# A change to a kernel

A Trainium2 kernel in Tile for eight cores. Each change is traced through the code before it is run; then its result is given, and at the end why.

## The reference

~~~python
import numpy as np
import jax
import jax.numpy as jnp
def _softmax(x, axis=-1):
    return jax.nn.softmax(x, axis=axis)
def _gelu(x):
    return jax.nn.gelu(x, approximate=True)
def _silu(x):
    return jax.nn.silu(x)
def _sigmoid(x):
    return jax.nn.sigmoid(x)
def _layernorm(x, axis=-1, eps=1e-5):
    m = jnp.mean(x, axis=axis, keepdims=True)
    v = jnp.var(x, axis=axis, keepdims=True)
    return (x - m) / jnp.sqrt(v + eps)
def _scatter_add(tgt, idx, src, axis=0):
    return tgt.at[idx].add(src)
def _segment_sum(src, seg, n):
    return jax.ops.segment_sum(src, seg, n)
kernel_name = 'mk_conv_preact_d1_conv_nchw768_fd60a1'
def setup_float32(seed: int = 0):
    np.random.seed(seed)
    _w = jnp.asarray
    def _rec_inputs():
        import jax
        import jax.numpy as jnp
        _gk = jax.random.key(0)
        x = -0.0001538 + 1 * jax.random.normal(jax.random.fold_in(_gk, 1), (8, 768, 32, 32), jnp.float32)
        return x
    x = _rec_inputs()
    def _L0_conv_setup():
        import jax, jax.numpy as jnp
        import numpy as np
        N_HEADS = 12
        D_EMBED = 768
        D_HEAD = D_EMBED // N_HEADS
        key = jax.random.key(0)
        k1, k2, k3, k4, k5 = jax.random.split(key, 5)
        b, c, h, w = (8, D_EMBED, 32, 32)
        scale = 1.0 / np.sqrt(D_EMBED)
        return {'x': jax.random.normal(k1, (b, c, h, w), dtype=jnp.float32), 'in_proj_w': jax.random.normal(k2, (3 * D_EMBED, D_EMBED), dtype=jnp.float32) * scale, 'in_proj_b': jax.random.normal(k3, (3 * D_EMBED,), dtype=jnp.float32) * 0.02, 'out_proj_w': jax.random.normal(k4, (D_EMBED, D_EMBED), dtype=jnp.float32) * scale, 'out_proj_b': jax.random.normal(k5, (D_EMBED,), dtype=jnp.float32) * 0.02}
    _L0_conv_all = _L0_conv_setup()
    _L0_conv_in = {k: v for k, v in _L0_conv_all.items() if k in ('in_proj_w', 'in_proj_b', 'out_proj_w', 'out_proj_b', )}
    del _L0_conv_all
    return {
        "x": x,
        "L0_conv_in_proj_w": _L0_conv_in["in_proj_w"],
        "L0_conv_in_proj_b": _L0_conv_in["in_proj_b"],
        "L0_conv_out_proj_w": _L0_conv_in["out_proj_w"],
        "L0_conv_out_proj_b": _L0_conv_in["out_proj_b"],
    }
def reference_float32(x, L0_conv_in_proj_w, L0_conv_in_proj_b, L0_conv_out_proj_w, L0_conv_out_proj_b):
    import jax
    import jax.numpy as jnp
    def _L0_conv_ref(x, in_proj_w, in_proj_b, out_proj_w, out_proj_b):
        import jax, jax.numpy as jnp
        import numpy as np
        N_HEADS = 12
        D_EMBED = 768
        D_HEAD = D_EMBED // N_HEADS
        b, c, h, w = x.shape
        s = h * w
        xs = x.reshape(b, c, s).transpose(0, 2, 1)
        qkv = xs @ in_proj_w.T + in_proj_b
        q, k, v = jnp.split(qkv, 3, axis=-1)
        q = q.reshape(b, s, N_HEADS, D_HEAD).transpose(0, 2, 1, 3)
        k = k.reshape(b, s, N_HEADS, D_HEAD).transpose(0, 2, 1, 3)
        v = v.reshape(b, s, N_HEADS, D_HEAD).transpose(0, 2, 1, 3)
        scores = jnp.einsum('bhqd,bhkd->bhqk', q, k) / jnp.sqrt(jnp.float32(D_HEAD))
        attn = jax.nn.softmax(scores, axis=-1)
        out = jnp.einsum('bhqk,bhkd->bhqd', attn, v)
        out = out.transpose(0, 2, 1, 3).reshape(b, s, c)
        out = out @ out_proj_w.T + out_proj_b
        return out.transpose(0, 2, 1).reshape(b, c, h, w)
    def _gn(v, G=32, eps=1e-5):
        B_, C_, H_, W_ = v.shape
        g = v.reshape(B_, G, C_ // G, H_, W_)
        m = jnp.mean(g, axis=(2, 3, 4), keepdims=True)
        s = jnp.var(g, axis=(2, 3, 4), keepdims=True)
        return ((g - m) / jnp.sqrt(s + eps)).reshape(v.shape)
    def _ln_c(v, eps=1e-6):
        m = jnp.mean(v, axis=1, keepdims=True)
        s = jnp.var(v, axis=1, keepdims=True)
        return (v - m) / jnp.sqrt(s + eps)
    def _ln_t(v, eps=1e-5):
        m = jnp.mean(v, axis=-1, keepdims=True)
        s = jnp.var(v, axis=-1, keepdims=True)
        return (v - m) / jnp.sqrt(s + eps)
    def _to_tokens(v):
        B_, C_, H_, W_ = v.shape
        return v.reshape(B_, C_, H_ * W_).transpose(0, 2, 1)
    def _from_tokens(t, like):
        B_, C_, H_, W_ = like.shape
        return t.transpose(0, 2, 1).reshape(B_, C_, H_, W_)
    x = x + _L0_conv_ref(_gn(x), L0_conv_in_proj_w, L0_conv_in_proj_b, L0_conv_out_proj_w, L0_conv_out_proj_b)
    return x
_drawn_inputs = setup_float32
def setup_float32(seed=0):
    import zlib
    import numpy as np
    out = dict(_drawn_inputs(seed))
    spreads = {}
    factors = {'L0_conv_in_proj_b': 2.841, 'L0_conv_out_proj_b': 2.783}
    for name, (base, spread) in spreads.items():
        noise = np.random.default_rng([zlib.crc32(name.encode()), seed]).standard_normal(out[name].shape)
        drawn = base * np.exp(spread * noise) if base else spread * noise
        out[name] = jnp.asarray(drawn.astype(out[name].dtype))
    for name, factor in factors.items():
        out[name] = (out[name] * factor).astype(out[name].dtype)
    return out
def setup_inputs():
    return {k: jnp.asarray(v).astype(jnp.bfloat16) for k, v in setup_float32(0).items()}
def reference(**inputs):
    out = reference_float32(**{k: v.astype(jnp.float32) for k, v in inputs.items()})
    return jax.tree.map(lambda v: v.astype(jnp.bfloat16), out)
~~~

## The kernel

This version passes the check below.

~~~python
from collections import deque
import concourse.bass as bass
from concourse import mybir
from concourse.libnrt import (
    PhysicalAddress,
    get_dma_mask_from_physical,
    logical_to_physical_core_id,
)
from concourse.masks import make_identity
F32 = mybir.dt.float32
BF16 = mybir.dt.bfloat16
AF = mybir.ActivationFunctionType
ALU = mybir.AluOpType
ET = mybir.EngineType
AX = mybir.AxisListType
NB, C, S = 8, 768, 1024
NCT = 6
NH, HD = 12, 64
NHP = 6
NKT = 8
QC = 256
NQC = S // QC
NU = 4
RING = 6
EPS = 1e-5
SAFE = 2.0**60
SQ_J = (2, 4, 5)
DVE_J = (0, 1, 3)
SUM_J = ((2, 512, 1024), (4, 0, 1024), (5, 0, 1024))
NWARM = (16, 8)
ORDER = """w5 w4 a0 q41 o2 o0 q00 a1 w3 q40 b1 w2 w1 k4 b0 o1 v01 q11 q31 k5 k3 q50 q30 v11 v31 v30 k0 k1 v21 q10 q51 k2 q20 q21 v00 v20 v10 q01"""
def input_shard_spec():
    return {}
def kernel(tc, ins, outs):
    nc = tc.nc
    x_d = ins["x"]
    w_in = ins["L0_conv_in_proj_w"]
    b_in = ins["L0_conv_in_proj_b"]
    w_out = ins["L0_conv_out_proj_w"]
    b_out = ins["L0_conv_out_proj_b"]
    out = outs[0]
    const = tc.sbuf_pool(name="const", bufs=1)
    with (
        const as const,
        tc.sbuf_pool(name="pring", bufs=RING) as pring,
        tc.sbuf_pool(name="work", bufs=2) as work,
        tc.tile_pool(name="recvd", bufs=1, space=bass.MemoryType.DRAM) as dpool,
        tc.psum_pool(name="psum", bufs=4) as psum,
    ):
        xt = const.tile([128, NCT, S], BF16, name="xt")
        xn = const.tile([128, NCT, S], BF16, name="xn")
        wt = const.tile([128, NCT, 3 * C], BF16, name="wt")
        wot = const.tile([128, NHP, NCT, 128], BF16, name="wot")
        kt = const.tile([128, NHP, S], BF16, name="kt")
        raw = const.tile([128, 18, C], BF16, name="raw")
        raw_o = const.tile([128, NCT, C], BF16, name="raw_o")
        qt = const.tile([128, NHP, S], BF16, name="qt")
        va = const.tile([128, NKT, NH, HD + 1], BF16, name="va")
        ident = const.tile([128, 128], BF16, name="ident")
        gmat = const.tile([128, 128], F32, name="gmat")
        bias_b = const.tile([18, 128], BF16, name="bias_b")
        bo_b = const.tile([128, NCT], BF16, name="bo_b")
        bias = const.tile([128, 18], F32, name="bias")
        bo = const.tile([128, NCT], F32, name="bo")
        stats = const.tile([128, 2 * len(DVE_J), 6], F32, name="stats")
        mv = const.tile([128, 2], F32, name="mv")
        pst = const.tile([128, 5, 2], F32, name="pst")
        gst = const.tile([128, 2], F32, name="gst")
        gsb = const.tile([128, 2], F32, name="gsb")
        rstd = const.tile([128, 1], F32, name="rstd")
        mhalf = const.tile([128, 1], F32, name="mhalf")
        nc.vector.memset(mhalf[:], -0.5)
        nc.vector.memset(pst[:, 4, 1:2], EPS * NCT / len(DVE_J))
        nbias = const.tile([128, 1], F32, name="nbias")
        rall = const.tile([128, NQC * NHP, 4], F32, name="rall")
        pid = nc.sync.partition_id()
        x_v = x_d.rearrange("b (p j) h w -> b p j (h w)", j=NCT)
        def load_w(t, n, eng):
            eng.dma_start(out=raw[:, t : t + n, :],
                          in_=w_in[t * 128 : (t + n) * 128, :].rearrange("(t p) c -> p t c", p=128))
        def load_x(j, n, eng, reg):
            eng.dma_start(out=xt[:, j : j + n, :],
                          in_=x_v[bass.ds(reg, 1), :, j : j + n, :].rearrange("b p j s -> (b p) j s"))
        load_w(6, 1, nc.scalar)
        load_w(0, 1, nc.scalar)
        for j in range(NCT):
            load_x(j, 1, nc.sync, pid)
        nc.gpsimd.dma_start(out=bias_b[:], in_=b_in.rearrange("(t p) -> t p", p=128))
        nc.gpsimd.dma_start(out=bo_b[:], in_=b_out.rearrange("(p j) -> p j", j=NCT))
        for w in ORDER.split():
            n = int(w[1])
            if w[0] == "w":
                load_w(6 + n, 1, nc.sync)
                load_w(n, 1, nc.sync)
            elif w[0] == "a":
                load_w(12 + 3 * n, 2, nc.sync)
            elif w[0] == "b":
                load_w(14 + 3 * n, 1, nc.sync)
        nc.sync.dma_start(out=raw_o[:], in_=w_out.rearrange("(p j) c -> p j c", j=NCT))
        make_identity(nc, ident[:])
        nc.gpsimd.memset(gmat[:], 0.25 * len(DVE_J) / NCT)
        gv = gmat[:].rearrange("p (a b) -> p a b", b=4)
        nc.gpsimd.affine_select(out=gv, in_=gv, pattern=[[-4, 32], [0, 4]], compare_op=ALU.is_ge,
                                fill=0.0, base=0, channel_multiplier=1)
        nc.gpsimd.affine_select(out=gv, in_=gv, pattern=[[4, 32], [0, 4]], compare_op=ALU.is_ge,
                                fill=0.0, base=3, channel_multiplier=-1)
        nc.gpsimd.memset(va[:, :, :, HD : HD + 1], 1.0)
        nc.gpsimd.tensor_copy(bo[:], bo_b[:])
        rows = (slice(0, 64), slice(64, 128))
        sync = mybir.DependencyInfo(mybir.DependencyClass.Sync, mybir.DependencyReason.DATA)
        def mm2(ks, a, lhsT, rhs, first, last):
            yield from passes(((0, ks), (1, ks)), a, lhsT, rhs, lambda p, k: p == 0 and first(k),
                              lambda p, k: p == 1 and last(k))
        def passes(seq, a, lhsT, rhs, first, last):
            fin = []
            was = None
            for p, ks in seq:
                if was not in (None, p):
                    yield
                    n = nc.tensor.nop()
                    for m in fin:
                        tc.add_manual_dep(n.ins, m.ins.name, sync, reason="row tiles swap banks")
                was = p
                for k in ks:
                    fin = []
                    for r in range(2):
                        b = r ^ p
                        fin.append(nc.tensor.matmul(a(k, b), lhsT=lhsT(k, r, b), rhs=rhs(k, r, b),
                                                    start=first(p, k), stop=last(p, k)))
        def mm6(a, n, lhsT, rhs):
            yield from mm2(range(NCT), lambda k, b: a[:, b, 0:n], lhsT, rhs, lambda k: k == 0, lambda k: k == NCT - 1)
        def acc_tile():
            return psum.tile([128, 2, 512], F32, name="acc", tag="ps")
        def acc_tile_b():
            return psum.tile([128, 2, 1024], BF16, name="accb", tag="ps")
        def wtrans(ts, cp=None):
            a = acc_tile_b()
            n = len(ts)
            for k, t in enumerate(ts):
                rv = raw[:, t, :].rearrange("p (c j) -> p j c", j=NCT)
                for j in range(NCT):
                    for r in range(2):
                        col = (k * NCT + j) * 64
                        nc.tensor.transpose(a[:, r, col : col + 64], rv[rows[r], j, :], ident[rows[r], rows[r]])
            for k, t in enumerate(ts):
                (cp or nc.vector.tensor_copy)(
                    wt[:, :, t * 128 : (t + 1) * 128].rearrange("p j (r o) -> p r j o", r=2),
                    a[:, :, k * 384 : (k + 1) * 384].rearrange("p r (j o) -> p r j o", j=NCT))
        def wotrans(js):
            a = acc_tile_b()
            for k, j in enumerate(js):
                for hp in range(NHP):
                    for r in range(2):
                        col = (k * NHP + hp) * 64
                        nc.tensor.transpose(
                            a[:, r, col : col + 64], raw_o[rows[r], j, hp * 128 : (hp + 1) * 128], ident[rows[r], rows[r]]
                        )
            for k, j in enumerate(js):
                nc.vector.tensor_copy(
                    wot[:, :, j, :].rearrange("p h (r o) -> p r h o", r=2),
                    a[:, :, k * 384 : (k + 1) * 384].rearrange("p r (h o) -> p r h o", h=NHP))
        def proj_k(hp):
            a = acc_tile()
            yield from mm6(a, 512,
                lambda j, r, b: wt[rows[r], j, C + hp * 128 : C + (hp + 1) * 128],
                lambda j, r, b: xn[rows[r], j, b * 512 : (b + 1) * 512])
            nc.vector.tensor_scalar(kt[:, hp, :], a[:].rearrange("p b s -> p (b s)"), bias[:, 6 + hp : 7 + hp], None, ALU.add)
        def proj_q(hp, half):
            a = acc_tile()
            s0 = half * 512
            yield from mm6(a, QC,
                lambda j, r, b: wt[rows[r], j, hp * 128 : (hp + 1) * 128],
                lambda j, r, b: xn[rows[r], j, s0 + b * QC : s0 + (b + 1) * QC])
            nc.vector.tensor_scalar(qt[:, hp, s0 : s0 + 512].rearrange("p (b s) -> p b s", b=2), a[:, :, 0:QC],
                                    bias[:, hp : hp + 1], None, ALU.add)
        def proj_v(st, half):
            a = acc_tile()
            o0 = 2 * C + half * 384
            yield from mm6(a, 384,
                lambda j, r, b: xn[rows[r], j, (st + b) * 128 : (st + b + 1) * 128],
                lambda j, r, b: wt[rows[r], j, o0 : o0 + 384])
            nc.vector.tensor_copy(va[:, st : st + 2, half * 6 : half * 6 + 6, 0:HD],
                                  a[:, :, 0:384].rearrange("p b (h d) -> p b h d", d=HD))
        ptiles = {}
        def score_unit(step, u):
            c, hp = step
            if u == 0:
                ptiles[step] = pring.tile([128, NU, 2, 2 * QC], BF16, name="pt", tag="pt")
            s = psum.tile([128, 2, 512], F32, name="sc", tag="ps")
            for k in range(2):
                for h in range(2):
                    nc.tensor.matmul(
                        s[:, h, k * QC : (k + 1) * QC],
                        lhsT=kt[rows[h], hp, (2 * u + k) * 128 : (2 * u + k + 1) * 128],
                        rhs=qt[rows[h], hp, c * QC : (c + 1) * QC], start=True, stop=True)
            nc.scalar.activation(ptiles[step][:, u, :, :], s[:, :, :], AF.Exp, scale=0.125)
        o_t = {}
        def av(step):
            c, hp = step
            if c not in o_t:
                o_t[c] = work.tile([128, 2, C], BF16, name="o_t", tag="o_t", bufs=NQC)
            p = ptiles.pop(step)
            a = acc_tile()
            early = NKT - 2 if step == (NQC - 1, NHP - 1) else NKT
            k1 = [(h, k) for h in range(2) for k in range(early)]
            k2 = [(h, k) for h in range(2) for k in range(early, NKT)]
            seq = ((0, k1), (1, k1 + k2), (0, k2)) if k2 else ((0, k1), (1, k1))
            yield from passes(seq,
                lambda i, b: a[:, b, i[0] * 65 : (i[0] + 1) * 65],
                lambda i, r, b: p[rows[r], i[1] // 2, i[0], (i[1] % 2) * QC + b * 128 : (i[1] % 2) * QC + (b + 1) * 128],
                lambda i, r, b: va[rows[r], i[1], 2 * hp + i[0], :],
                lambda q, i: q == 0 and i == (0, 0), lambda q, i: q == seq[-1][0] and i == seq[-1][1][-1])
            av4 = a[:, :, 0:130].rearrange("p q (h d) -> p q h d", d=65)
            rr = rall[:, c * NHP + hp, :].rearrange("p (q h) -> p q h", q=2)
            nc.vector.reciprocal(rr, av4[:, :, :, 64])
            nc.vector.tensor_tensor(
                o_t[c][:, :, hp * 128 : (hp + 1) * 128].rearrange("p q (h d) -> p q h d", d=HD),
                av4[:, :, :, 0:64], rr.unsqueeze(3).to_broadcast([128, 2, 2, 64]), ALU.mult)
        ot_t = {}
        def otrans(c, hps):
            if c not in ot_t:
                ot_t[c] = work.tile([128, NHP, QC], BF16, name="ot_t", tag="ot_t")
            a = acc_tile_b()
            for k, hp in enumerate(hps):
                for q in range(2):
                    for r in range(2):
                        col = (k * 2 + q) * 64
                        nc.tensor.transpose(
                            a[:, r, col : col + 64], o_t[c][rows[r], q, hp * 128 : (hp + 1) * 128], ident[rows[r], rows[r]])
            for k, hp in enumerate(hps):
                for r in range(2):
                    nc.vector.tensor_scalar(
                        ot_t[c][:, hp, :].rearrange("p (q r s) -> p r q s", q=2, r=2)[:, r],
                        a[:, r, k * 128 : (k + 1) * 128].rearrange("p (q s) -> p q s", q=2),
                        bias[:, 12 + hp : 13 + hp], None, ALU.add)
        y_t = {}
        def outproj(c, jp):
            if jp == 0:
                y_t[c] = work.tile([128, NCT, QC], BF16, name="y_t", tag="y_t")
            a = acc_tile()
            yield from mm6(a, QC,
                lambda hp, r, b: wot[rows[r], hp, 2 * jp + b, :],
                lambda hp, r, b: ot_t[c][rows[r], hp, :])
            emit_y(c, jp, a)
        def outproj_early(c, hold):
            y_t[c] = work.tile([128, NCT, QC], BF16, name="y_t", tag="y_t")
            hold[:] = [acc_tile()]
            yield from outproj_part(c, hold[0], ((0, range(NHP - 1)), (1, range(NHP - 1))))
        def outproj_late(c, hold):
            yield from outproj_part(c, hold[0], ((1, (NHP - 1,)), (0, (NHP - 1,))))
            emit_y(c, 0, hold[0])
        def outproj_part(c, a, seq):
            yield from passes(seq, lambda hp, b: a[:, b, 0:QC],
                lambda hp, r, b: wot[rows[r], hp, b, :],
                lambda hp, r, b: ot_t[c][rows[r], hp, :],
                lambda p, hp: p == 0 and hp == 0, lambda p, hp: p == 0 and hp == NHP - 1)
        def emit_y(c, jp, a):
            for b in range(2):
                j = 2 * jp + b
                nc.vector.scalar_tensor_tensor(
                    y_t[c][:, j, :], a[:, b, 0:QC], bo[:, j : j + 1],
                    xt[:, j, c * QC : (c + 1) * QC], ALU.add, ALU.add)
        out_v = out.rearrange("b (p j) h w -> b p j (h w)", j=NCT)
        recv_d = dpool.tile([128, 7, NCT * QC], BF16, name="recv_d")
        raw_r = raw[:, 0:14, :].rearrange("p (r a) c -> p r (a c)", r=7)
        wt_r = wt[:].rearrange("p j o -> p (j o)")[:, 0 : 7 * NCT * QC].rearrange("p (r a) -> p r a", r=7)
        recvs = [recv_d[:], raw_r, raw_r, wt_r]
        flag = const.tile([128, 1], F32, name="flag")
        flag2 = const.tile([128, 2], F32, name="flag2")
        flags = const.tile([128, 8], F32, name="flags")
        flag_i = const.tile([1, 1], mybir.dt.int32, name="flag_i")
        ones = const.tile([128, 1], F32, name="ones")
        nc.gpsimd.memset(flags[:], 0.0)
        nc.gpsimd.memset(ones[:], 1.0)
        coll = []
        def open_collective(c):
            last = c == NQC - 1
            cm = tc.collective(replica_groups=[list(range(8))], shared_outs=[recvs[c]] + [flags[:]] * last,
                               sems=NCT + 1 if last else 1, alternate_barrier_sems=True)
            coll[:] = [cm, cm.__enter__()]
        def close_collective():
            coll[0].__exit__(None, None, None)
        def to_root(sem, src, dst, store):
            cc = coll[1]
            for arm in tc.SwitchCoreId([ET.Pool, ET.SP], n=256):
                rank = arm.logical % 8
                root_l = arm.logical - rank
                def phys(lg):
                    return logical_to_physical_core_id(lg, arm.node_id_4, trn_type="TRN2")
                if rank:
                    pa = PhysicalAddress.from_phys(phys(root_l), node_id=arm.node_id_4)
                    mask = get_dma_mask_from_physical(arm.pa.phys, pa.phys)
                    cc.remote_dma(dst[:, rank - 1, :], src, remote_sem=sem,
                                  pid=pa.pnc, routing_id=pa.rid, dma_engine_mask=mask)
                else:
                    n = sum(
                        bin(get_dma_mask_from_physical(phys(root_l + r), arm.pa.phys)).count("1")
                        for r in range(1, 8)
                    )
                    cc.wait_entry_barrier(synchronizes=[dst])
                    cc.wait_inc(sem, n, acquire=[dst])
                    store()
        def gather(c, si, j0, nj):
            y = y_t[c]
            dst = recvs[c][:, :, j0 * QC : (j0 + nj) * QC]
            def store():
                ov = out_v[:, :, j0 : j0 + nj, c * QC : (c + 1) * QC]
                nc.sync.dma_start(out=ov[0], in_=y[:, j0 : j0 + nj, :])
                for j in range(nj):
                    nc.sync.dma_start(out=ov[1:8, :, j, :].rearrange("r p s -> p r s"),
                                      in_=dst[:, :, j * QC : (j + 1) * QC])
            to_root(coll[1].sems[si], y[:, j0 : j0 + nj, :].rearrange("p j s -> p (j s)"), dst, store)
        def gather_flags():
            r = rall[:].rearrange("p a b -> p (a b)")
            nc.vector.tensor_reduce(flag2[:, 0:1], r, AX.X, ALU.max)
            nc.vector.tensor_reduce(flag2[:, 1:2], r, AX.X, ALU.min)
            nc.vector.tensor_scalar(flag2[:, 0:1], flag2[:, 0:1], SAFE, None, ALU.is_gt)
            nc.vector.tensor_scalar(flag2[:, 1:2], flag2[:, 1:2], 1.0 / SAFE, None, ALU.is_lt)
            nc.vector.tensor_tensor(flag[:], flag2[:, 0:1], flag2[:, 1:2], ALU.add)
            to_root(coll[1].sems[NCT], flag[:], flags[:].unsqueeze(2)[:, 0:7, :],
                    lambda: nc.sync.dma_start(out=flags[:, 7:8], in_=flag[:]))
        def exact():
            nc.sync.dma_start(out=raw[:], in_=w_in.rearrange("(t p) c -> p t c", p=128))
            for t in range(18):
                a = psum.tile([128, NCT, 128], BF16, name="xa", tag="ps")
                rv = raw[:, t, :].rearrange("p (c j) -> p j c", j=NCT)
                for j in range(NCT):
                    nc.tensor.transpose(a[:, j, :], rv[:, j, :], ident[:])
                nc.vector.tensor_copy(wt[:, :, t * 128 : (t + 1) * 128], a[:])
            with tc.For_i(0, NB, 1) as b:
                nc.sync.dma_start(out=xt[:], in_=x_v[bass.ds(b, 1)].rearrange("b p j s -> (b p) j s"))
                st = work.tile([128, 2 * NCT, 6], F32, name="xst", tag="xst", bufs=1)
                sc = work.tile([128, 8], F32, name="xsc", tag="xsc", bufs=1)
                for i in range(2 * NCT):
                    nc.vector.bn_stats(st[:, i, :], xt[:, i // 2, (i % 2) * 512 : (i % 2) * 512 + 512])
                nc.vector.bn_aggr(sc[:, 0:2], st[:].rearrange("p a b -> p (a b)"))
                nc.vector.scalar_tensor_tensor(sc[:, 1:2], sc[:, 0:1], sc[:, 0:1], sc[:, 1:2], ALU.mult, ALU.add)
                g = psum.tile([128, 2], F32, name="xg", tag="ps")
                nc.tensor.matmul(g[:], lhsT=gmat[:], rhs=sc[:, 0:2], start=True, stop=True)
                nc.vector.tensor_scalar(sc[:, 2:4], g[:], NCT / len(DVE_J), None, ALU.mult)
                nc.vector.scalar_tensor_tensor(sc[:, 4:5], sc[:, 2:3], sc[:, 2:3], sc[:, 3:4], ALU.mult, ALU.subtract)
                nc.vector.tensor_scalar(sc[:, 5:6], sc[:, 4:5], -1.0, EPS, ALU.mult, ALU.add)
                nc.gpsimd.tensor_tensor(sc[:, 6:7], sc[:, 5:6], mhalf[:], ALU.pow)
                for j in range(NCT):
                    nc.vector.tensor_scalar(xn[:, j, :], xt[:, j, :], sc[:, 2:3], sc[:, 6:7], ALU.subtract, ALU.mult)
                for hp in range(NHP):
                    for dst, o0, bi in ((qt, 0, 0), (kt, C, 6)):
                        a = acc_tile()
                        for h in range(2):
                            for j in range(NCT):
                                nc.tensor.matmul(a[:, h, :], lhsT=wt[:, j, o0 + hp * 128 : o0 + (hp + 1) * 128],
                                                 rhs=xn[:, j, h * 512 : (h + 1) * 512], start=j == 0, stop=j == NCT - 1)
                        nc.vector.tensor_scalar(dst[:, hp, :], a[:].rearrange("p b s -> p (b s)"),
                                                bias[:, bi + hp : bi + hp + 1], None, ALU.add)
                for t in range(NKT):
                    a = acc_tile()
                    for h in range(2):
                        for j in range(NCT):
                            nc.tensor.matmul(a[:, h, 0:384], lhsT=xn[:, j, t * 128 : (t + 1) * 128],
                                             rhs=wt[:, j, 2 * C + h * 384 : 2 * C + (h + 1) * 384],
                                             start=j == 0, stop=j == NCT - 1)
                    nc.vector.tensor_copy(va[:, t, :, 0:HD].rearrange("p (a h) d -> p a h d", a=2),
                                          a[:, :, 0:384].rearrange("p a (h d) -> p a h d", d=HD))
                for c in range(NQC):
                    o = work.tile([128, 2, C], BF16, name="xo", tag="o_t", bufs=NQC)
                    for q in range(2):
                        for hd in range(NH):
                            hp, rw = hd // 2, rows[hd % 2]
                            s = acc_tile()
                            s0 = c * QC + q * 128
                            for h in range(2):
                                nc.tensor.matmul(s[:, h, :], lhsT=qt[rw, hp, s0 : s0 + 128],
                                                 rhs=kt[rw, hp, h * 512 : (h + 1) * 512], start=True, stop=True)
                            m = work.tile([128, 4], F32, name="xm", tag="xm")
                            nc.vector.tensor_reduce(m[:, 0:1], s[:].rearrange("p a b -> p (a b)"), AX.X, ALU.max)
                            nc.vector.tensor_scalar(m[:, 1:2], m[:, 0:1], -0.125, None, ALU.mult)
                            p = pring.tile([128, 2, S], BF16, name="xp", tag="pt")
                            nc.scalar.activation(p[:, 0, :], s[:].rearrange("p a b -> p (a b)"), AF.Exp,
                                                 scale=0.125, bias=m[:, 1:2], accum_out=m[:, 2:3])
                            nc.vector.reciprocal(m[:, 3:4], m[:, 2:3])
                            a = psum.tile([128, NKT, 128], BF16, name="xpt", tag="ps")
                            for k in range(NKT):
                                nc.tensor.transpose(a[:, k, :], p[:, 0, k * 128 : (k + 1) * 128], ident[:])
                            nc.vector.tensor_copy(p[:, 1, :], a[:].rearrange("p k q -> p (k q)"))
                            u = psum.tile([128, HD], F32, name="xu", tag="ps")
                            for k in range(NKT):
                                nc.tensor.matmul(u[:], lhsT=p[:, 1, k * 128 : (k + 1) * 128], rhs=va[:, k, hd, 0:HD],
                                                 start=k == 0, stop=k == NKT - 1)
                            nc.vector.tensor_scalar(o[:, q, hd * HD : (hd + 1) * HD], u[:], m[:, 3:4], None, ALU.mult)
                    ot = work.tile([128, NHP, QC], BF16, name="xot", tag="ot_t")
                    for hp in range(NHP):
                        a = psum.tile([128, QC], BF16, name="xoa", tag="ps")
                        for q in range(2):
                            nc.tensor.transpose(a[:, q * 128 : (q + 1) * 128], o[:, q, hp * 128 : (hp + 1) * 128], ident[:])
                        nc.vector.tensor_scalar(ot[:, hp, :], a[:], bias[:, 12 + hp : 13 + hp], None, ALU.add)
                    y = work.tile([128, NCT, QC], BF16, name="xy", tag="y_t")
                    for j in range(NCT):
                        a = psum.tile([128, QC], F32, name="xya", tag="ps")
                        for hp in range(NHP):
                            nc.tensor.matmul(a[:], lhsT=wot[:, hp, j, :], rhs=ot[:, hp, :],
                                             start=hp == 0, stop=hp == NHP - 1)
                        nc.vector.scalar_tensor_tensor(y[:, j, :], a[:], bo[:, j : j + 1],
                                                       xt[:, j, c * QC : (c + 1) * QC], ALU.add, ALU.add)
                    nc.sync.dma_start(out=out_v[bass.ds(b, 1), :, :, c * QC : (c + 1) * QC].rearrange("b p j s -> (b p) j s"),
                                      in_=y[:])
        def plan():
            P = 0.263
            static = []
            ready = {("w", 0): 0.0}
            def add(key, deps, cost, dve, fn, *a):
                static.append((key, deps, cost, dve, lambda: fn(*a)))
            def add_k(hp):
                add(("k", hp), [("w", hp)], 12 * P, 1.2, proj_k, hp)
            def add_q(hp, c):
                add(("q", hp, c), [("w", hp)], 6 * P, 0.65, proj_q, hp, c)
            def add_v(st, half):
                add(("v", st, half), [("wv", half)], 9 * P, 0.9, proj_v, st, half)
            def add_w(hp):
                add(("w", hp), [("raw", f"w{hp}")], 0.55, 1.0, wtrans, (6 + hp, hp))
            at = -4.4
            for w in ORDER.split():
                if w[0] in "wab":
                    at += 0.6 * {"w": 2, "a": 2, "b": 1}[w[0]]
                    ready["raw", w] = at
            ready["raw", "o"] = at + 3.6
            for w in ORDER.split():
                n = [int(d) for d in w if d.isdigit()]
                if w[0] == "k":
                    add_k(*n)
                elif w[0] == "q":
                    add_q(*n)
                elif w[0] == "v":
                    add_v(2 * n[0], n[1])
                elif w[0] == "w":
                    add_w(*n)
                elif w[0] == "a":
                    add(("wv0", n[0]), [("raw", w)], 0.55, 1.0, wtrans, (12 + 3 * n[0], 13 + 3 * n[0]))
                elif w[0] == "b":
                    add(("wv", n[0]), [("wv0", n[0]), ("raw", w)], 0.3, 0.5, wtrans, (14 + 3 * n[0],))
                else:
                    add(("wo", n[0]), [("raw", "o")], 0.55, 1.0, wotrans, (2 * n[0], 2 * n[0] + 1))
            steps = [(c, hp) for c in range(NQC) for hp in range(NHP)]
            units = deque()
            cand = []
            avq = []
            post = deque()
            t = 0.0
            dve_free = 0.0
            act = [0.0]
            ps = [0.0] * 4
            nps = 0
            AHEAD = 1
            av_done = 0
            extra = 0
            av_left = {c: set(range(NHP)) for c in range(NQC)}
            issued_steps = 0
            ACT = 0.92
            LAT = 0.25
            def unit_at(s, u):
                c, hp = s
                if u == 0 and issued_steps - av_done >= RING:
                    return None
                r = [ready.get(("q", hp, c // 2)), ready.get(("k", hp))]
                return None if None in r else max(r + [ps[nps % 4], act[0] - AHEAD])
            def deps_at(deps, slot=True):
                r = [ready.get(d) for d in deps]
                return None if None in r else max(r + [ps[nps % 4]] * slot)
            def issue_unit():
                nonlocal t, issued_steps, nps
                s, u = units.popleft()
                if u == 0:
                    issued_steps += 1
                score_unit(s, u)
                t += 2 * P / 2
                act[0] = max(act[0], t + LAT) + ACT
                ps[nps % 4] = act[0] + LAT
                nps += 1
                if u == NU - 1:
                    avq.append((act[0] + LAT, s))
            def next_unit():
                nonlocal extra
                if not units:
                    for s in steps:
                        if s[0] and ("k", NHP - 1) not in ready and extra >= 7:
                            break
                        if s[0] == NQC - 1 and steps[0][0] < s[0]:
                            break
                        r = unit_at(s, 0)
                        if r is not None and r <= max(t, ps[nps % 4], act[0] - AHEAD):
                            units.extend((s, u) for u in range(NU))
                            steps.remove(s)
                            extra += s[0] > 0
                            break
                        if r is not None:
                            cand.append(r)
                return unit_at(*units[0]) if units else None
            def start(item):
                nonlocal t, nps
                key, cost, dve, fn = item
                g = fn()
                if key == "late":
                    slot = hold_slot.pop()
                else:
                    slot = nps % 4
                    ps[slot] = 1e9
                    nps += 1
                if g is None:
                    t += cost
                    done(item, slot)
                    return None
                next(g)
                t += cost / 2
                return item, slot, g
            def done(item, slot):
                nonlocal dve_free
                dve_free = max(dve_free, t + LAT) + item[2]
                ps[slot] = dve_free + LAT
                key = item[0]
                if isinstance(key, tuple):
                    ready[key] = dve_free + LAT
                if isinstance(key, tuple) and key[0] == "av":
                    c, hp = key[1:]
                    av_left[c].remove(hp)
                    if c == NQC - 1:
                        post_last(hp)
                    elif not av_left[c] & set(range(hp // 3 * 3, hp // 3 * 3 + 3)):
                        post_half(c, hp // 3, not av_left[c])
            def finish(run):
                nonlocal t
                item, slot, g = run
                for _ in g:
                    pass
                t += item[1] / 2
                if item[0] == "early":
                    hold_slot.append(slot)
                else:
                    done(item, slot)
            hold = []
            hold_slot = []
            def post_half(c, half, last):
                post.append(([("av", c, 3 * half + i) for i in range(3)], ("ot", c, half), 0.3, 0.6,
                             lambda: otrans(c, range(3 * half, 3 * half + 3))))
                if last:
                    for jp in range(3):
                        def f(jp=jp):
                            yield from outproj(c, jp)
                            if jp == 2:
                                gather(c, 0, 0, NCT)
                                close_collective()
                                open_collective(c + 1)
                        post.append(([("ot", c, 0), ("ot", c, 1), ("wo", 0), ("wo", 1), ("wo", 2)],
                                     None, 6 * P, 0.7, f))
            def post_last(hp):
                c = NQC - 1
                for part, hps in enumerate(((0, 1, 2), (3, 4), (5,))):
                    if hp in hps and not av_left[c] & set(hps):
                        post.append(([("av", c, h) for h in hps], ("ot", c, part), 0.1 * len(hps), 0.2 * len(hps),
                                     lambda hps=hps: otrans(c, hps)))
                if hp == NHP - 2:
                    post.append(([("ot", c, 0), ("ot", c, 1), ("wo", 0), ("wo", 1), ("wo", 2)],
                                 "early", 5 * P, 0, lambda: outproj_early(c, hold)))
                if hp == NHP - 1:
                    for jp in range(3):
                        def f(jp=jp):
                            yield from outproj(c, jp) if jp else outproj_late(c, hold)
                            for i in range(2):
                                gather(c, 2 * jp + i, 2 * jp + i, 1)
                            if jp == 0:
                                gather_flags()
                        post.append(([("ot", c, 2)], None if jp else "late", 6 * P if jp else P, 0.7, f))
            def choose(r):
                nonlocal av_done
                if post and post[0][1] == "early" and (steps or len(units) > 1 or static):
                    r0 = None
                else:
                    r0 = post and deps_at(post[0][0], post[0][1] != "late")
                hungry = r is None and act[0] - t < 2.0 and issued_steps - av_done < RING
                if post and r0 is not None:
                    if r0 <= t:
                        return post.popleft()[1:]
                    cand.append(r0)
                for kind in ("static", "av") if hungry else ("av", "static"):
                    if kind == "static":
                        for i, it in enumerate(static[:10]):
                            r = deps_at(it[1])
                            if r is not None and r <= t:
                                del static[i]
                                return (it[0],) + it[2:]
                            if r is not None:
                                cand.append(r)
                        continue
                    for i, (at, s) in enumerate(avq):
                        r = deps_at([("v", st, s[1] // 3) for st in range(0, NKT, 2)])
                        if r is not None:
                            r = max(r, at - 0.9 * (s == (NQC - 1, NHP - 1)))
                            if r <= t:
                                del avq[i]
                                av_done += 1
                                return ("av",) + s, 1.07, 0.45, lambda: av(s)
                            cand.append(r)
                return None
            def unit_now():
                r = next_unit()
                if r is not None and r <= t:
                    issue_unit()
                    return True, r
                if r is not None:
                    cand.append(r)
                return False, r
            open_runs = deque()
            while steps or units or avq or post or static or open_runs:
                cand.clear()
                did, r = unit_now()
                if did:
                    while unit_now()[0]:
                        pass
                    if open_runs:
                        finish(open_runs.popleft())
                    continue
                item = choose(r) if len(open_runs) < 2 else None
                if item is not None:
                    prev = open_runs.popleft() if open_runs else None
                    run = start(item)
                    if run is not None:
                        open_runs.append(run)
                    if prev is not None:
                        finish(prev)
                    continue
                if open_runs:
                    t += 0.15
                    finish(open_runs.popleft())
                    continue
                t = max(t + 0.01, min(cand))
            print("planned", t, act[0], dve_free)
        with tc.manual_schedule(engines={ET.PE}):
            open_collective(0)
            wtrans((6, 0), nc.scalar.copy)
            wgt = 1.0 / (len(DVE_J) * S)
            for i, j in enumerate(SQ_J):
                nc.scalar.activation(kt[:, j, :], xt[:, j, :], AF.Square, scale=wgt**0.5,
                                     accum_out=pst[:, 1 + i, 1:2])
                if i == 0:
                    nc.scalar.activation(qt[:, j, 0:512], xt[:, j, 0:512], AF.Identity, scale=wgt,
                                         accum_out=pst[:, 4, 0:1])
            for j in range(NCT):
                if j in DVE_J:
                    for h in range(2):
                        nc.vector.bn_stats(stats[:, 2 * DVE_J.index(j) + h, :], xt[:, j, h * 512 : (h + 1) * 512])
                else:
                    i = SQ_J.index(j)
                    _, lo, hi = SUM_J[i]
                    nc.vector.tensor_scalar(xn[:, j, lo:hi], xt[:, j, lo:hi], wgt, None, ALU.mult, ALU.add,
                                            accum_out=pst[:, 1 + i, 0:1])
            nc.vector.bn_aggr(mv[:], stats[:].rearrange("p a b -> p (a b)"))
            nc.vector.tensor_copy(pst[:, 0, 0:1], mv[:, 0:1])
            nc.vector.scalar_tensor_tensor(
                pst[:, 0, 1:2], mv[:, 0:1], mv[:, 0:1], mv[:, 1:2], ALU.mult, ALU.add)
            warm = psum.tile([128, 2, 512], F32, name="warm", tag="ps")
            b_ps = psum.tile([128, 18], BF16, name="b_ps", tag="ps")
            nc.tensor.transpose(b_ps[:], bias_b[:], ident[0:18, 0:18])
            def keep_warm(n):
                for i in range(n):
                    for r in range(2):
                        nc.tensor.matmul(warm[:, r, :], lhsT=ident[rows[r], :], rhs=raw[rows[r], 6, 0:512],
                                         start=True, stop=True)
            keep_warm(NWARM[0])
            g_ps = psum.tile([128, 5, 2], F32, name="g_ps", tag="ps")
            nc.tensor.matmul(g_ps[:], lhsT=gmat[:], rhs=pst[:], start=True, stop=True)
            keep_warm(NWARM[1])
            nc.vector.tensor_reduce(gst[:], g_ps[:].rearrange("p g t -> p t g"), AX.X, ALU.add)
            nc.vector.scalar_tensor_tensor(gsb[:, 0:1], gst[:, 0:1], gst[:, 0:1], gst[:, 1:2], ALU.mult, ALU.subtract)
            nc.vector.tensor_scalar(gsb[:, 1:2], gsb[:, 0:1], -1.0, None, ALU.mult)
            nc.gpsimd.tensor_tensor(rstd[:], gsb[:, 1:2], mhalf[:], ALU.pow)
            nc.vector.scalar_tensor_tensor(nbias[:], gst[:, 0:1], -1.0, rstd[:], ALU.mult, ALU.mult)
            for j in range(NCT):
                if j in (2, 5):
                    nc.scalar.activation(xn[:, j, :], xt[:, j, :], AF.Identity, scale=rstd[:], bias=nbias[:])
                else:
                    nc.vector.tensor_scalar(xn[:, j, :], xt[:, j, :], gst[:, 0:1], rstd[:], ALU.subtract, ALU.mult)
            nc.vector.tensor_copy(bias[:], b_ps[:])
            plan()
            close_collective()
        nc.vector.tensor_reduce(flag2[:, 0:1], flags[:], AX.X, ALU.max)
        f_ps = psum.tile([1, 1], F32, name="f_ps", tag="ps")
        nc.tensor.matmul(f_ps[:], lhsT=flag2[:, 0:1], rhs=ones[:], start=True, stop=True)
        nc.vector.tensor_scalar(flag_i[:], f_ps[:], 0.0, None, ALU.is_gt)
        unsafe = nc.values_load(flag_i[0:1, 0:1], min_val=0, max_val=1)
        with tc.If(unsafe > 0):
            exact()
~~~

## The check

Each version is built for the chip and then run in the instruction-level simulator with its race detector on. The run must end, and the outputs must be finite and agree with the reference within bounds. A version can fail by a data race, a semaphore race, a deadlock, NaN or inf, wrong values, a read of memory that it has not written, or a refusal by the build. The simulator fills memory that was never written with NaN and refuses most reads of bytes that still belong to an earlier tile. Tile gives a tile its slot at its first write; tiles of one tag take their slots in the order in which the code first writes them, while other ready work may be reordered; a deadlock over slots is found when the kernel is built.

## Change 1, to the kernel above

~~~diff
--- before.py
+++ after.py
@@ -115,8 +115,9 @@
             fin = []
             was = None
             for p, ks in seq:
+                if was is not None:
+                    yield
                 if was not in (None, p):
-                    yield
                     n = nc.tensor.nop()
                     for m in fin:
                         tc.add_manual_dep(n.ins, m.ins.name, sync, reason="row tiles swap banks")
@@ -204,7 +205,7 @@
             early = NKT - 2 if step == (NQC - 1, NHP - 1) else NKT
             k1 = [(h, k) for h in range(2) for k in range(early)]
             k2 = [(h, k) for h in range(2) for k in range(early, NKT)]
-            seq = ((0, k1), (1, k1 + k2), (0, k2)) if k2 else ((0, k1), (1, k1))
+            seq = ((0, k1), (1, k1), (1, k2), (0, k2)) if k2 else ((0, k1), (1, k1))
             yield from passes(seq,
                 lambda i, b: a[:, b, i[0] * 65 : (i[0] + 1) * 65],
                 lambda i, r, b: p[rows[r], i[1] // 2, i[0], (i[1] % 2) * QC + b * 128 : (i[1] % 2) * QC + (b + 1) * 128],
@@ -234,6 +235,9 @@
                         a[:, r, k * 128 : (k + 1) * 128].rearrange("p (q s) -> p q s", q=2),
                         bias[:, 12 + hp : 13 + hp], None, ALU.add)
         y_t = {}
+        order = []
+        def after(a, b):
+            tc.add_manual_dep(a.ins, b.ins.name, sync, reason="order on the engine")
         def outproj(c, jp):
             if jp == 0:
                 y_t[c] = work.tile([128, NCT, QC], BF16, name="y_t", tag="y_t")
@@ -242,10 +246,13 @@
                 lambda hp, r, b: wot[rows[r], hp, 2 * jp + b, :],
                 lambda hp, r, b: ot_t[c][rows[r], hp, :])
             emit_y(c, jp, a)
-        def outproj_early(c, hold):
+        def last_av(hold):
+            c = NQC - 1
             y_t[c] = work.tile([128, NCT, QC], BF16, name="y_t", tag="y_t")
             hold[:] = [acc_tile()]
-            yield from outproj_part(c, hold[0], ((0, range(NHP - 1)), (1, range(NHP - 1))))
+            g = [av((c, NHP - 1)), outproj_part(c, hold[0], ((0, range(NHP - 1)), (1, range(NHP - 1))))]
+            for i in (1, 0, 1, 0, 0):
+                next(g[i], None)
         def outproj_late(c, hold):
             yield from outproj_part(c, hold[0], ((1, (NHP - 1,)), (0, (NHP - 1,))))
             emit_y(c, 0, hold[0])
@@ -257,9 +264,9 @@
         def emit_y(c, jp, a):
             for b in range(2):
                 j = 2 * jp + b
-                nc.vector.scalar_tensor_tensor(
+                order.append(nc.vector.scalar_tensor_tensor(
                     y_t[c][:, j, :], a[:, b, 0:QC], bo[:, j : j + 1],
-                    xt[:, j, c * QC : (c + 1) * QC], ALU.add, ALU.add)
+                    xt[:, j, c * QC : (c + 1) * QC], ALU.add, ALU.add))
         out_v = out.rearrange("b (p j) h w -> b p j (h w)", j=NCT)
         recv_d = dpool.tile([128, 7, NCT * QC], BF16, name="recv_d")
         raw_r = raw[:, 0:14, :].rearrange("p (r a) c -> p r (a c)", r=7)
@@ -276,7 +283,7 @@
         def open_collective(c):
             last = c == NQC - 1
             cm = tc.collective(replica_groups=[list(range(8))], shared_outs=[recvs[c]] + [flags[:]] * last,
-                               sems=NCT + 1 if last else 1, alternate_barrier_sems=True)
+                               sems=NCT + 1 if last else 3, alternate_barrier_sems=True)
             coll[:] = [cm, cm.__enter__()]
         def close_collective():
             coll[0].__exit__(None, None, None)
@@ -312,8 +319,8 @@
             to_root(coll[1].sems[si], y[:, j0 : j0 + nj, :].rearrange("p j s -> p (j s)"), dst, store)
         def gather_flags():
             r = rall[:].rearrange("p a b -> p (a b)")
-            nc.vector.tensor_reduce(flag2[:, 0:1], r, AX.X, ALU.max)
-            nc.vector.tensor_reduce(flag2[:, 1:2], r, AX.X, ALU.min)
+            after(nc.vector.tensor_reduce(flag2[:, 0:1], r, AX.X, ALU.max), order[-1])
+            after(nc.vector.tensor_reduce(flag2[:, 1:2], r, AX.X, ALU.min), order[-1])
             nc.vector.tensor_scalar(flag2[:, 0:1], flag2[:, 0:1], SAFE, None, ALU.is_gt)
             nc.vector.tensor_scalar(flag2[:, 1:2], flag2[:, 1:2], 1.0 / SAFE, None, ALU.is_lt)
             nc.vector.tensor_tensor(flag[:], flag2[:, 0:1], flag2[:, 1:2], ALU.add)
@@ -504,6 +511,14 @@
                     slot = nps % 4
                     ps[slot] = 1e9
                     nps += 1
+                if key == ("av", NQC - 1, NHP - 1):
+                    hold_slot.append(slot)
+                    slot = nps % 4
+                    ps[slot] = 1e9
+                    nps += 1
+                if key == "late":
+                    finish((item, slot, g))
+                    return None
                 if g is None:
                     t += cost
                     done(item, slot)
@@ -531,10 +546,7 @@
                 for _ in g:
                     pass
                 t += item[1] / 2
-                if item[0] == "early":
-                    hold_slot.append(slot)
-                else:
-                    done(item, slot)
+                done(item, slot)
             hold = []
             hold_slot = []
             def post_half(c, half, last):
@@ -544,8 +556,8 @@
                     for jp in range(3):
                         def f(jp=jp):
                             yield from outproj(c, jp)
+                            gather(c, jp, 2 * jp, 2)
                             if jp == 2:
-                                gather(c, 0, 0, NCT)
                                 close_collective()
                                 open_collective(c + 1)
                         post.append(([("ot", c, 0), ("ot", c, 1), ("wo", 0), ("wo", 1), ("wo", 2)],
@@ -556,9 +568,6 @@
                     if hp in hps and not av_left[c] & set(hps):
                         post.append(([("av", c, h) for h in hps], ("ot", c, part), 0.1 * len(hps), 0.2 * len(hps),
                                      lambda hps=hps: otrans(c, hps)))
-                if hp == NHP - 2:
-                    post.append(([("ot", c, 0), ("ot", c, 1), ("wo", 0), ("wo", 1), ("wo", 2)],
-                                 "early", 5 * P, 0, lambda: outproj_early(c, hold)))
                 if hp == NHP - 1:
                     for jp in range(3):
                         def f(jp=jp):
@@ -570,10 +579,7 @@
                         post.append(([("ot", c, 2)], None if jp else "late", 6 * P if jp else P, 0.7, f))
             def choose(r):
                 nonlocal av_done
-                if post and post[0][1] == "early" and (steps or len(units) > 1 or static):
-                    r0 = None
-                else:
-                    r0 = post and deps_at(post[0][0], post[0][1] != "late")
+                r0 = deps_at(post[0][0], post[0][1] != "late") if post else None
                 hungry = r is None and act[0] - t < 2.0 and issued_steps - av_done < RING
                 if post and r0 is not None:
                     if r0 <= t:
@@ -590,12 +596,16 @@
                                 cand.append(r)
                         continue
                     for i, (at, s) in enumerate(avq):
-                        r = deps_at([("v", st, s[1] // 3) for st in range(0, NKT, 2)])
+                        final = s == (NQC - 1, NHP - 1)
+                        r = deps_at([("ot", NQC - 1, 0), ("ot", NQC - 1, 1)] + [("wo", w) for w in range(3)] if final else
+                                    [("v", st, s[1] // 3) for st in range(0, NKT, 2)])
                         if r is not None:
-                            r = max(r, at - 0.9 * (s == (NQC - 1, NHP - 1)))
+                            r = max(r, at - 1.9 * final)
                             if r <= t:
                                 del avq[i]
                                 av_done += 1
+                                if final:
+                                    return ("av",) + s, 1.07 + 5 * P, 0.45, lambda: last_av(hold)
                                 return ("av",) + s, 1.07, 0.45, lambda: av(s)
                             cand.append(r)
                 return None
@@ -680,7 +690,7 @@
             nc.vector.tensor_copy(bias[:], b_ps[:])
             plan()
             close_collective()
-        nc.vector.tensor_reduce(flag2[:, 0:1], flags[:], AX.X, ALU.max)
+        after(nc.vector.tensor_reduce(flag2[:, 0:1], flags[:], AX.X, ALU.max), order[-1])
         f_ps = psum.tile([1, 1], F32, name="f_ps", tag="ps")
         nc.tensor.matmul(f_ps[:], lhsT=flag2[:, 0:1], rhs=ones[:], start=True, stop=True)
         nc.vector.tensor_scalar(flag_i[:], f_ps[:], 0.0, None, ALU.is_gt)
~~~

### Trace

1. Hunks in order.
 - `passes`: yields before every entry of `seq` after the first. The nop stays tied to a change of `p`.
 - `av`: the last step's `seq` grows to four entries; PSUM tag "ps".
 - `order` and `after`: a list of vector instructions and a manual dependency.
 - `last_av` replaces `outproj_early`: two "ps" tiles, `y_t[3]`, two generators stepped by hand.
 - `emit_y`: appends to `order`.
 - `open_collective`: 3 semaphores instead of 1 for chunks 0 to 2.
 - `gather_flags`: its two reductions of `rall` go after `order[-1]`.
 - `start`: a second slot count for the last `av`; "late" finishes at once.
 - `finish`, `post_half`, `post_last`, `choose`: early branch removed, three gathers per chunk, new dependencies for the final `av`.
 - Tail: the reduction of `flags` goes after `order[-1]`.

2. `passes` with two entries. For `mm2`, `seq` is `((0, ks), (1, ks))`. The first trip has `was` None, so no yield. The second has `was` 0 and `p` 1, so it yields, then emits the nop with dependencies on the two matmuls in `fin`. That equals the old order. Neighbouring entries of equal `p` yield without a nop; their row-to-bank map `b = r ^ p` does not change, so no row tile enters a bank the other was writing. This closes.

3. Row tiles across the interleaving. The Trainium skill's PSUM page says different row tiles may not write one bank at the same time. In `last_av`, `hold[0]` and the `av` tile are separate tiles of two banks each, so only swaps within a tile matter. The projection's second part starts with a nop on its own `fin`; the `av` second part likewise. No bank is entered by both row tiles without that nop.

4. Slots of tag "ps", 4 in all. `acc_tile()` for `hold` is called first and `next(g[1])` writes it first; the `av` tile follows. The planner mirrors this: `start` takes one slot, puts it in `hold_slot`, then takes another. Later come `otrans(3, (5,))`, then "late" with no new tile, then `jp` 1 and `jp` 2. With `hold` in slot n, the planner counts these at n+2, n+3 and n+4, which in its count is `hold`'s slot after `emit_y(c, 0, hold[0])` has read it. No cycle of slots appears.

5. Does the hand stepping of `last_av` run both generators to the end? For `step == (3, 5)`, `early` is 6, `k1` has 12 pairs and `k2` is `(0,6) (0,7) (1,6) (1,7)`. So `seq = ((0, k1), (1, k1), (1, k2), (0, k2))`, with a yield before entries 2, 3 and 4: three yields.
 The loop is `for i in (1, 0, 1, 0, 0): next(g[i], None)`.
 - `g[1]`, first: projection part 0, `hp` 0 to 4, stops at its yield.
 - `g[0]`, first: `(0, k1)`, 24 matmuls, stops before entry 2.
 - `g[1]`, second: nop, part 1; it ends and `next` returns None.
 - `g[0]`, second: nop, `(1, k1)`, stops before entry 3.
 - `g[0]`, third: `(1, k2)`, stops before entry 4.
 A fourth step of `g[0]` would be needed for the nop, `(0, k2)` and everything after `yield from passes` in `av`. The tuple holds three zeros only.

6. Does anything else drive `g[0]` further? `last_av` contains no `yield`, so it is a plain function and returns None. `start` receives `g` as None, adds the cost, calls `done(item, slot)` and returns None. The list `g` is local and its generator is dropped. `finish` never sees it. Hence these lines never issue for step (3, 5): the `(0, k2)` matmuls, `nc.vector.reciprocal(rr, ...)` into `rall[:, 23, :]`, and the `tensor_tensor` into `o_t[3][:, :, 640:768]`.

7. Who else writes those bytes? `o_t[3]` is one of four slots (`bufs=NQC`), one per chunk, each column range written only by its own `av`. Steps (3, 0) to (3, 4) write columns 0 to 639. `rall` has no memset; index `c * NHP + hp` equal to 23 belongs to (3, 5) alone. `exact()` writes an "o_t" slot only later and only behind `tc.If`.

8. Who reads them? `done` with key `("av", 3, 5)` removes 5 from `av_left[3]` and calls `post_last(5)`. That posts `otrans(3, (5,))`, whose transposes take `o_t[c][rows[r], q, hp * 128 : (hp + 1) * 128]` with `hp` 5, exactly columns 640 to 767. Nothing wrote them. The result is copied with a bias into `ot_t[3][:, 5, :]`, and "late" plus `jp` 1 and 2 contract over it. Separately `gather_flags` reduces all of `rall`, including the unwritten row 23. Both reads occur on every core and on every schedule.

9. The gathers of chunks 0 to 2. `gather(c, jp, 2 * jp, 2)` uses `sems[0..2]`, one per gather, with three allocated. Destination columns are `[0:512]`, `[512:1024]`, `[1024:1536]`, disjoint within `recvs[c]`. Each wait counts its own semaphore. `y_t` columns `2*jp` and `2*jp+1` were just written by `emit_y`. `ov[1:8, :, j, :]` with `nj` 2 pairs with `dst[:, :, j * QC : ...]` in shape. `close_collective` follows the third gather. No shared count is seen.

10. The `after` calls. `order[-1]` at `gather_flags` is the second instruction of `emit_y(3, 0, ...)`, issued before it, also on the vector engine. At the tail it is the last `emit_y`. All three edges point backwards, so no cycle. They do not supply the missing write of `rall`.

11. `start` for "late": the slot is popped from `hold_slot`, which the final `av` filled; `finish` then runs the generator wholly, so `outproj_late`, its gathers and `gather_flags` are issued. `deps_at` for the final `av` needs `("ot", 3, 1)`, posted after (3, 4); the posting order allows that. The planner ends.

12. Weighing. The gathers, slots and bank swaps hold. The certain fault is the abandoned `av` generator: columns 640 to 767 of `o_t[3]` and row 23 of `rall` are read without a writer. The transposes in `otrans(3, (5,))` are the first readers in program order. The simulator's NaN fill would then spread through the projection of chunk 3, so NaN is the same fault seen later. The forecast is a failure by a read of never-written memory.

Verdict before the run: it reads memory that it has not written, or goes out of bounds (chance of passing: 3 in 100).

### Result

The version produced NaN or inf.

~~~text
concourse.bass_interp.WorkerFailure: Worker process crashed during simulation: 3 (exit code 1), 8 (exit code 1)
Worker 3 raised bass_rust.NonfiniteError: accb_7417 has 16384 nan elements, 100%
(The other workers' errors are in this exception's `raised`, and on stderr.)
~~~

## Trying a fix

Steps 5 to 8 found this fault. The message's accb is the tile of otrans(3, (5,)), its number likely the 128 by 128 elements that one tensor_scalar there reads, all NaN. The tuple (1, 0, 1, 0, 0) lacks the fourth step of g[0].

~~~diff
--- before.py
+++ after.py
@@ -252,5 +252,5 @@
             hold[:] = [acc_tile()]
             g = [av((c, NHP - 1)), outproj_part(c, hold[0], ((0, range(NHP - 1)), (1, range(NHP - 1))))]
-            for i in (1, 0, 1, 0, 0):
+            for i in (1, 0, 1, 0, 0, 0):
                 next(g[i], None)
         def outproj_late(c, hold):
~~~

The fourth step issues the nop, the (0, k2) matmuls, the reciprocal and the product, so columns 640 to 767 of o_t[3] and row 23 of rall are written before their readers. All 16 early and 8 late head and key pairs then count in both parts, with one start per bank. Tile and slot orders stay. What remains is a fault that the NaN hid, in the three gathers per chunk or the late flags. Chance of passing: 91 in 100.

The patched version passed the check.

The run confirms that the one added entry cures the fault, with no order beyond the nop that `passes` already holds and nothing given up: the interleaving, the gathers and the late flags stay. No hunk was tested alone, and the patched version was not run on a chip. The forecast's "All 16 early and 8 late head and key pairs" is false: `k1` has 12 pairs and `k2` has 4, so 16 in all. The check asked for no other change.

## Why change 1 failed

The deciding rule comes from the code: a Python generator issues only what it is driven to, and three yields need four calls of `next`. Before the change `finish` drove this `av` with `for _ in g`, which runs to the end whatever the number of yields.

On a chip the run is harmed too, although no run shows it: the code leaves the last head pair of chunk 3 uncomputed, so stale SBUF bytes would enter its output projection.

The trace in hindsight. The cause was right, but the reported form was not the one named first. Step 5 decided it by counting yields against calls, and steps 6 to 8 followed the dropped writes to their readers. Step 12 says "a failure by a read of never-written memory"; the true report is a `NonfiniteError` on `accb`, the NaN form that the step put second, and it came on the transposed tile, before the projection through which step 12 had the NaN spread. The other counts hold: 12 pairs and 24 matmuls, row 23, columns 640 to 767. No step rested on left-out lines. The patched version, differing by one entry, settles steps 4, 9, 10 and 11 for the simulator; step 3 rests on the code alone, since nothing printed says that the simulator reports two row tiles meeting in a bank. The second read named, `rall` row 23 in `gather_flags`, is still made in it but finds written bytes, since the reciprocal now issues.

To carry over. When a change drives a generator by a hand-written list of `next` calls, count the yields for the exact arguments passed and check that one further call runs the code after the last yield, because `next(g, None)` hides a generator left unfinished.
